# First full version: GNN layers by a dense edge-count matrix, then an LSTM over the nodes, in raw engine blocks with hand-placed semaphores

A Trainium2 kernel in raw Bass, reviewed for correctness before it was run.

## The reference

~~~python
import numpy as np
import jax
import jax.numpy as jnp
def _softmax(x, axis=-1):
    return jax.nn.softmax(x, axis=axis)
def _gelu(x):
    return jax.nn.gelu(x, approximate=True)
def _silu(x):
    return jax.nn.silu(x)
def _sigmoid(x):
    return jax.nn.sigmoid(x)
def _layernorm(x, axis=-1, eps=1e-05):
    m = jnp.mean(x, axis=axis, keepdims=True)
    v = jnp.var(x, axis=axis, keepdims=True)
    return (x - m) / jnp.sqrt(v + eps)
def _scatter_add(tgt, idx, src, axis=0):
    return tgt.at[idx].add(src)
def _segment_sum(src, seg, n):
    return jax.ops.segment_sum(src, seg, n)
kernel_name = 'mk_gnn_ffn_d1_gnn_r8_aaa181'
def setup_inputs(seed: int=0):
    np.random.seed(seed)
    _w = jnp.asarray
    def _rec_inputs():
        import jax
        import jax.numpy as jnp
        _gk = jax.random.key(seed)
        x = -6.415e-05 + 1 * jax.random.normal(jax.random.fold_in(_gk, 1), (1250, 512), jnp.float32)
        src = jax.random.randint(jax.random.fold_in(_gk, 2), (20000,), 0, 1250, jnp.int32)
        dst = jnp.minimum((1250 * jax.random.uniform(jax.random.fold_in(_gk, 3), (20000,)) ** 2.0).astype(jnp.int32), 9999)
        _o = jnp.argsort(dst, stable=True)
        src = src[_o]
        dst = dst[_o]
        return (x, src, dst)
    x, src, dst = _rec_inputs()
    def _L0_gnn_setup():
        import jax, jax.numpy as jnp
        import numpy as np
        N, E, D_IN, D_H = (2500, 40000, 512, 512)
        ALPHA = 0.1
        LAMBDA = 1.0
        def _gcn2_layer(h, h0, src, dst, norm, w1, w2, b, layer):
            beta = float(np.log(LAMBDA / layer + 1.0))
            x = h * norm
            agg = jax.ops.segment_sum(x[src], dst, num_segments=h.shape[0])
            agg = agg * norm
            f = agg * (1.0 - ALPHA)
            f0 = h0 * ALPHA
            rst = (1.0 - beta) * f + beta * (f @ w1) + (1.0 - beta) * f0 + beta * (f0 @ w2) + b
            return jax.nn.relu(rst)
        key = jax.random.key(seed)
        ks = jax.random.split(key, 12)
        feat = jax.random.normal(ks[0], (N, D_IN), dtype=jnp.float32)
        src = jax.random.randint(ks[1], (E,), 0, N, dtype=jnp.int32)
        dst = jax.random.randint(ks[2], (E,), 0, N, dtype=jnp.int32)
        s = 0.05
        fc_w = jax.random.normal(ks[3], (D_H, D_IN), dtype=jnp.float32) * s
        fc_b = jax.random.normal(ks[4], (D_H,), dtype=jnp.float32) * s
        w1_1 = jax.random.normal(ks[5], (D_H, D_H), dtype=jnp.float32) * s
        w2_1 = jax.random.normal(ks[6], (D_H, D_H), dtype=jnp.float32) * s
        b_1 = jax.random.normal(ks[7], (D_H,), dtype=jnp.float32) * s
        w1_2 = jax.random.normal(ks[8], (D_H, D_H), dtype=jnp.float32) * s
        w2_2 = jax.random.normal(ks[9], (D_H, D_H), dtype=jnp.float32) * s
        b_2 = jax.random.normal(ks[10], (D_H,), dtype=jnp.float32) * s
        return {'feat': feat, 'src': src, 'dst': dst, 'fc_w': fc_w, 'fc_b': fc_b, 'w1_1': w1_1, 'w2_1': w2_1, 'b_1': b_1, 'w1_2': w1_2, 'w2_2': w2_2, 'b_2': b_2}
    _L0_gnn_all = _L0_gnn_setup()
    _L0_gnn_in = {k: v for k, v in _L0_gnn_all.items() if k in ('fc_w', 'fc_b', 'w1_1', 'w2_1', 'b_1', 'w1_2', 'w2_2', 'b_2')}
    del _L0_gnn_all
    def _L0_ffn_setup():
        import jax, jax.numpy as jnp
        import numpy as np
        INPUT_SIZE = 512
        HIDDEN_SIZE = 512
        key = jax.random.key(seed)
        ks = jax.random.split(key, 9)
        B, T, I, H = (64, 512, INPUT_SIZE, HIDDEN_SIZE)
        scale = 1.0 / np.sqrt(I + H)
        x = jax.random.normal(ks[0], (B, T, I), dtype=jnp.float32)
        def lin(kw, kb):
            W = jax.random.uniform(kw, (I + H, H), minval=-scale, maxval=scale, dtype=jnp.float32)
            b = jax.random.uniform(kb, (H,), minval=-scale, maxval=scale, dtype=jnp.float32)
            return (W, b)
        W_f, b_f = lin(ks[1], ks[2])
        W_i, b_i = lin(ks[3], ks[4])
        W_c, b_c = lin(ks[5], ks[6])
        W_o, b_o = lin(ks[7], ks[8])
        return {'x': x, 'W_f': W_f, 'b_f': b_f, 'W_i': W_i, 'b_i': b_i, 'W_c': W_c, 'b_c': b_c, 'W_o': W_o, 'b_o': b_o}
    _L0_ffn_all = _L0_ffn_setup()
    _L0_ffn_in = {k: v for k, v in _L0_ffn_all.items() if k in ('W_f', 'b_f', 'W_i', 'b_i', 'W_c', 'b_c', 'W_o', 'b_o')}
    del _L0_ffn_all
    return {'x': x, 'src': src, 'dst': dst, 'L0_gnn_fc_w': _L0_gnn_in['fc_w'], 'L0_gnn_fc_b': _L0_gnn_in['fc_b'], 'L0_gnn_w1_1': _L0_gnn_in['w1_1'], 'L0_gnn_w2_1': _L0_gnn_in['w2_1'], 'L0_gnn_b_1': _L0_gnn_in['b_1'], 'L0_gnn_w1_2': _L0_gnn_in['w1_2'], 'L0_gnn_w2_2': _L0_gnn_in['w2_2'], 'L0_gnn_b_2': _L0_gnn_in['b_2'], 'L0_ffn_W_f': _L0_ffn_in['W_f'], 'L0_ffn_b_f': _L0_ffn_in['b_f'], 'L0_ffn_W_i': _L0_ffn_in['W_i'], 'L0_ffn_b_i': _L0_ffn_in['b_i'], 'L0_ffn_W_c': _L0_ffn_in['W_c'], 'L0_ffn_b_c': _L0_ffn_in['b_c'], 'L0_ffn_W_o': _L0_ffn_in['W_o'], 'L0_ffn_b_o': _L0_ffn_in['b_o']}
def reference(x, src, dst, L0_gnn_fc_w, L0_gnn_fc_b, L0_gnn_w1_1, L0_gnn_w2_1, L0_gnn_b_1, L0_gnn_w1_2, L0_gnn_w2_2, L0_gnn_b_2, L0_ffn_W_f, L0_ffn_b_f, L0_ffn_W_i, L0_ffn_b_i, L0_ffn_W_c, L0_ffn_b_c, L0_ffn_W_o, L0_ffn_b_o):
    import jax
    import jax.numpy as jnp
    def _L0_gnn_ref(feat, src, dst, fc_w, fc_b, w1_1, w2_1, b_1, w1_2, w2_2, b_2):
        import jax, jax.numpy as jnp
        import numpy as np
        N, E, D_IN, D_H = (2500, 40000, 512, 512)
        ALPHA = 0.1
        LAMBDA = 1.0
        def _gcn2_layer(h, h0, src, dst, norm, w1, w2, b, layer):
            beta = float(np.log(LAMBDA / layer + 1.0))
            x = h * norm
            agg = jax.ops.segment_sum(x[src], dst, num_segments=h.shape[0])
            agg = agg * norm
            f = agg * (1.0 - ALPHA)
            f0 = h0 * ALPHA
            rst = (1.0 - beta) * f + beta * (f @ w1) + (1.0 - beta) * f0 + beta * (f0 @ w2) + b
            return jax.nn.relu(rst)
        n = feat.shape[0]
        h = feat @ fc_w.T + fc_b
        deg = jax.ops.segment_sum(jnp.ones_like(dst, dtype=h.dtype), dst, num_segments=n)
        norm = jnp.clip(deg, 1.0, None) ** (-0.5)
        norm = norm[:, None]
        res = _gcn2_layer(h, h, src, dst, norm, w1_1, w2_1, b_1, layer=1)
        out = _gcn2_layer(res, h, src, dst, norm, w1_2, w2_2, b_2, layer=2)
        return out
    def _L0_ffn_ref(x, W_f, b_f, W_i, b_i, W_c, b_c, W_o, b_o):
        import jax, jax.numpy as jnp
        import numpy as np
        INPUT_SIZE = 512
        HIDDEN_SIZE = 512
        B, T, I = x.shape
        H = W_f.shape[1]
        h0 = jnp.zeros((B, H), dtype=x.dtype)
        c0 = jnp.zeros((B, H), dtype=x.dtype)
        def step(carry, x_t):
            h_prev, c_prev = carry
            combined = jnp.concatenate((x_t, h_prev), axis=1)
            f_t = jax.nn.sigmoid(combined @ W_f + b_f)
            i_t = jax.nn.sigmoid(combined @ W_i + b_i)
            c_tilde = jnp.tanh(combined @ W_c + b_c)
            c_t = f_t * c_prev + i_t * c_tilde
            o_t = jax.nn.sigmoid(combined @ W_o + b_o)
            h_t = o_t * jnp.tanh(c_t)
            return ((h_t, c_t), h_t)
        _, hs = jax.lax.scan(step, (h0, c0), jnp.swapaxes(x, 0, 1))
        return jnp.swapaxes(hs, 0, 1)
    x = x + _L0_gnn_ref(_layernorm(x, axis=-1), src, dst, L0_gnn_fc_w, L0_gnn_fc_b, L0_gnn_w1_1, L0_gnn_w2_1, L0_gnn_b_1, L0_gnn_w1_2, L0_gnn_w2_2, L0_gnn_b_2)
    x = x + _L0_ffn_ref(_layernorm(x, axis=-1)[None], L0_ffn_W_f, L0_ffn_b_f, L0_ffn_W_i, L0_ffn_b_i, L0_ffn_W_c, L0_ffn_b_c, L0_ffn_W_o, L0_ffn_b_o)[0]
    return x
_drawn_inputs = setup_inputs
def setup_inputs(seed=0):
    import zlib
    import numpy as np
    out = dict(_drawn_inputs(seed))
    spreads = {}
    factors = {'L0_gnn_fc_b': 3.595,
     'L0_gnn_w2_1': 5.481,
     'L0_gnn_b_1': 3.331,
     'L0_ffn_W_f': 4.816,
     'L0_ffn_b_f': 64.0,
     'L0_ffn_W_i': 2.897,
     'L0_ffn_b_i': 64.0,
     'L0_ffn_b_c': 7.274,
     'L0_ffn_W_o': 2.81,
     'L0_ffn_b_o': 61.563}
    for name, (base, spread) in spreads.items():
        noise = np.random.default_rng([zlib.crc32(name.encode()), seed]).standard_normal(out[name].shape)
        drawn = base * np.exp(spread * noise) if base else spread * noise
        out[name] = jnp.asarray(drawn.astype(out[name].dtype))
    for name, factor in factors.items():
        out[name] = (out[name] * factor).astype(out[name].dtype)
    return out
~~~

## The kernel

A first version; none has passed the check yet.

The kernel turns the edge list into a dense count matrix by multiplying bf16 one-hot rows, so that both graph aggregations become plain matmuls. Each layer's mixing terms are folded into its weights. The LSTM's input projections are computed for all nodes at once, and a hardware loop then runs the 1250 recurrent steps. One SBUF arena is reused across phases, and the eight PSUM banks rotate under one `filled` and one `emptied` semaphore each.

~~~python
from contextlib import ExitStack
import math
import concourse.bass as bass
from concourse import mybir
F32 = mybir.dt.float32
BF16 = mybir.dt.bfloat16
I32 = mybir.dt.int32
I16 = mybir.dt.int16
ALU = mybir.AluOpType
ACT = mybir.ActivationFunctionType
P = 128
BANKS = 8
BANK = 512
ALPHA = 0.1
LAMBDA = 1.0
EPS = 1e-5
def gnn_lstm_kernel(nc, x, src, dst, fc_w, fc_b, w1_1, w2_1, b_1, w1_2, w2_2, b_2,
                    W_f, b_f, W_i, b_i, W_c, b_c, W_o, b_o, out):
    N, D = x.shape
    E = src.shape[0]
    K = D // P
    R = 125
    T = N // R
    ET = E // R
    CT = 5
    CHUNKS = ET // CT
    G = 4 * K
    NBLK = [(a, min(BANK, N - a)) for a in range(0, N, BANK)]
    B = len(NBLK)
    assert T * R == N and ET * R == E and CHUNKS * CT == ET and CHUNKS % 2 == 0 and T % 2 == 0
    with ExitStack() as ctx:
        def sb(name, shape, dt=F32):
            return ctx.enter_context(nc.sbuf_tensor(name, shape, dt))
        def sem(name):
            return ctx.enter_context(nc.semaphore(name))
        X_AT = 0
        ROWS_AT = X_AT + T * D
        GW_AT = ROWS_AT + T * D
        A_AT = GW_AT + 6 * K * D
        COL_AT = A_AT + T * N
        END = COL_AT + 3 * K * N
        arena = sb("arena", [P, END])
        def region(at, n, parts=P):
            return arena[0:parts, at:at + n]
        xr = region(X_AT, T * D, R).rearrange("p (t d) -> p t d", t=T)
        rows = region(ROWS_AT, T * D, R).rearrange("p (t d) -> p t d", t=T)
        gw = [region(GW_AT + n * K * D, K * D).rearrange("p (k d) -> p k d", k=K) for n in range(6)]
        fcw, fct, w11, w21, w12, w22 = gw
        adj = region(A_AT, T * N, R).rearrange("p (t n) -> p t n", t=T)
        colA, h0T, aggT = [region(COL_AT + n * K * N, K * N).rearrange("p (k n) -> p k n", k=K)
                           for n in range(3)]
        OH = CT * N // 2
        hot = [[region(COL_AT + (2 * b + s) * OH, OH, R).bitcast(BF16).rearrange("p (t n) -> p t n", t=CT)
                for s in range(2)] for b in range(2)]
        AT = COL_AT + 4 * OH
        iota = region(AT, N // 2, R).bitcast(I16)
        edge_i = [region(AT + N // 2 + s * ET, ET, R).bitcast(I32) for s in range(2)]
        edge_f = [region(AT + N // 2 + (2 + s) * ET, ET, R) for s in range(2)]
        assert AT + N // 2 + 4 * ET <= END
        zT = region(ROWS_AT, G * N).rearrange("p (g n) -> p g n", g=G)
        WX_AT = COL_AT - G * D
        assert ROWS_AT + G * N <= WX_AT
        wx = region(WX_AT, G * D).rearrange("p (k g d) -> p k g d", k=K, g=4)
        wh = region(COL_AT + K * N, G * D).rearrange("p (k g d) -> p k g d", k=K, g=4)
        hT = region(WX_AT, K * N).rearrange("p (k n) -> p k n", k=K)
        ident = sb("ident", [P, P])
        ones = sb("ones", [P, P])
        norm_b = sb("norm_b", [P, N])
        norm_c = sb("norm_c", [P, T])
        bias_r = sb("bias_r", [3 * K + G, P])
        bias = sb("bias", [P, 3 * K + G])
        stats = sb("stats", [P, T, 6])
        mv = sb("mv", [P, T, 2])
        rstd = sb("rstd", [P, T])
        cell = sb("cell", [P, K])
        h_now = sb("h_now", [P, K])
        z_now = sb("z_now", [P, G])
        gates = sb("gates", [P, G])
        ig = sb("ig", [P, K])
        fc = sb("fc", [P, K])
        tc = sb("tc", [P, K])
        ps = ctx.enter_context(nc.psum_tensor("ps", [P, BANKS, BANK], F32))
        edges_in = sem("edges_in")
        x_in = sem("x_in")
        w_in = sem("w_in")
        bias_in = sem("bias_in")
        wx_in = sem("wx_in")
        wh_in = sem("wh_in")
        stored = sem("stored")
        consts = sem("consts")
        edges_f = sem("edges_f")
        hot_ready = sem("hot_ready")
        counted = sem("counted")
        added = sem("added")
        filled = [sem(f"filled{b}") for b in range(BANKS)]
        emptied = [sem(f"emptied{b}") for b in range(BANKS)]
        chained = sem("chained")
        stat_ready = sem("stat_ready")
        var_ready = sem("var_ready")
        std_ready = sem("std_ready")
        root_ready = sem("root_ready")
        norm_ready = sem("norm_ready")
        cell_step = sem("cell_step")
        hT_ready = sem("hT_ready")
        folded = sem("folded")
        h_ready = sem("h_ready")
        gates_ready = sem("gates_ready")
        z_ready = sem("z_ready")
        act_ready = sem("act_ready")
        c_ready = sem("c_ready")
        tc_ready = sem("tc_ready")
        ln_rows = sem("ln_rows")
        counts = {"bias": 1, "fct": K, "deg": B, "xT": T, "norm": 1, "h0": K * B, "h0r": T,
                  "agg1": K * B, "res1": K * B, "res1r": T, "agg2": K * B, "res2": K * B,
                  "res2r": T, "x2T": T, "z": G * B, "out": T}
        first, at = {}, 0
        for name, c in counts.items():
            first[name] = at
            at += c
        def bank(stage, i):
            return ps[:, (first[stage] + i) % BANKS, :]
        def wait_filled(eng, stage, i):
            n = first[stage] + i
            eng.wait_ge(filled[n % BANKS], n // BANKS + 1)
        def wait_emptied(eng, stage, i):
            n = first[stage] + i
            eng.wait_ge(emptied[n % BANKS], n // BANKS + 1)
        def wait_bank(eng, stage, i):
            n = first[stage] + i
            if n >= BANKS:
                eng.wait_ge(emptied[n % BANKS], n // BANKS)
        def fill(ins, stage, i):
            ins.then_inc(filled[(first[stage] + i) % BANKS], 1)
        def empty(ins, stage, i):
            ins.then_inc(emptied[(first[stage] + i) % BANKS], 1)
        block = ctx.enter_context(nc.Block())
        @block.sync
        def _(sp):
            for s, e in ((0, src), (1, dst)):
                sp.dma_start(edge_i[s], e.rearrange("(p t) -> p t", p=R)).then_inc(edges_in, 16)
            sp.dma_start(xr, x.rearrange("(t p) d -> p t d", p=R)).then_inc(x_in, 16)
            at = 0
            for b in (fc_b, b_1, b_2, b_f, b_i, b_o, b_c):
                sp.dma_start(bias_r[at:at + K, :], b.rearrange("(k p) -> k p", p=P)).then_inc(bias_in, 16)
                at += K
            for to, w in ((fcw, fc_w), (w11, w1_1), (w21, w2_1), (w12, w1_2), (w22, w2_2)):
                sp.dma_start(to, w.rearrange("(k p) d -> p k d", p=P)).then_inc(w_in, 16)
            for i in range(K * B - BANKS, K * B):
                wait_emptied(sp, "agg2", i)
            for g, w in enumerate((W_f, W_i, W_o, W_c)):
                sp.dma_start(wx[:, :, g, :], w[0:D, :].rearrange("(k p) d -> p k d", p=P)).then_inc(wx_in, 16)
            for i in range(K * B - BANKS, K * B):
                wait_emptied(sp, "res2", i)
            for g, w in enumerate((W_f, W_i, W_o, W_c)):
                sp.dma_start(wh[:, :, g, :], w[D:2 * D, :].rearrange("(k p) d -> p k d", p=P)).then_inc(wh_in, 16)
            out_v = out.rearrange("(t p) d -> p t d", p=R)
            for t in range(T):
                wait_emptied(sp, "out", t)
                sp.dma_start(out_v[:, t, :], xr[:, t, :]).then_inc(stored, 16)
            sp.wait_ge(stored, 16 * T)
        @block.gpsimd
        def _(pool):
            nc.gpsimd.iota(iota, [[1, N]], base=0, channel_multiplier=0).then_inc(consts, 1)
            nc.gpsimd.memset(ident[:, :], 0.0).then_inc(consts, 1)
            nc.gpsimd.memset(ones[:, :], 1.0).then_inc(consts, 1)
            pool.wait_ge(consts, 3)
            nc.gpsimd.affine_select(out=ident[:, :], in_=ident[:, :], compare_op=ALU.not_equal, fill=1.0,
                                    base=0, pattern=[[-1, P]], channel_multiplier=1).then_inc(consts, 1)
        @block.tensor
        def _(pe):
            def count_chunk(c, b):
                with pe.Fori(0, T // 2) as mp:
                    for half in range(2):
                        m = mp * 2 + half
                        pe.wait_ge(hot_ready, c + 1)
                        pe.wait_ge(added, c * T + m + 1)
                        for t in range(CT):
                            for n, (a, w) in enumerate(NBLK):
                                mm = nc.tensor.matmul(ps[0:R, B * half + n, 0:w],
                                                      hot[b][0][:, t, bass.ds(m * R, R)],
                                                      hot[b][1][:, t, a:a + w],
                                                      start=(t == 0), stop=(t == CT - 1))
                        mm.then_inc(counted, 1)
            with pe.Fori(0, CHUNKS // 2) as cp:
                count_chunk(cp * 2, 0)
                count_chunk(cp * 2 + 1, 1)
            pe.wait_ge(consts, 4)
            pe.wait_ge(added, CHUNKS * T + 2)
            pe.wait_ge(bias_in, 16 * 7)
            fill(nc.tensor.transpose(bank("bias", 0)[:, 0:3 * K + G], bias_r[:, :], ident[0:3 * K + G, 0:3 * K + G]),
                 "bias", 0)
            pe.wait_ge(w_in, 16 * 5)
            for o in range(K):
                for i in range(K):
                    mm = nc.tensor.transpose(bank("fct", o)[:, i * P:(i + 1) * P], fcw[:, o, i * P:(i + 1) * P],
                                             ident[:, :])
                fill(mm, "fct", o)
            for n, (a, w) in enumerate(NBLK):
                wait_bank(pe, "deg", n)
                for s in range(T):
                    mm = nc.tensor.matmul(bank("deg", n)[:, 0:w], ones[0:R, :], adj[:, s, a:a + w],
                                          start=(s == 0), stop=(s == T - 1))
                fill(mm, "deg", n)
            def to_columns(stage):
                for t in range(T):
                    wait_bank(pe, stage, t)
                    for k in range(K):
                        mm = nc.tensor.transpose(bank(stage, t)[:, k * R:(k + 1) * R],
                                                 rows[:, t, k * P:(k + 1) * P], ident[0:R, 0:R])
                    fill(mm, stage, t)
            def to_rows(stage, cols, ready):
                for i in ready:
                    wait_emptied(pe, *i)
                for t in range(T):
                    wait_bank(pe, stage, t)
                    for k in range(K):
                        mm = nc.tensor.transpose(bank(stage, t)[0:R, k * P:(k + 1) * P],
                                                 cols[:, k, t * R:(t + 1) * R], ident[:, :])
                    fill(mm, stage, t)
            def dense(stage, pairs):
                for f in range(K):
                    for n, (a, w) in enumerate(NBLK):
                        wait_bank(pe, stage, f * B + n)
                        for j, (wt, cols) in enumerate(pairs):
                            for k in range(K):
                                mm = nc.tensor.matmul(bank(stage, f * B + n)[:, 0:w], wt[:, k, f * P:(f + 1) * P],
                                                      cols[:, k, a:a + w], start=(j + k == 0),
                                                      stop=(j == len(pairs) - 1 and k == K - 1))
                        fill(mm, stage, f * B + n)
            def gather(stage, before):
                for f in range(K):
                    for n, (a, w) in enumerate(NBLK):
                        wait_bank(pe, stage, f * B + n)
                        for s in range(T):
                            if f + n == 0:
                                wait_emptied(pe, before, s)
                            mm = nc.tensor.matmul(bank(stage, f * B + n)[:, 0:w], rows[:, s, f * P:(f + 1) * P],
                                                  adj[:, s, a:a + w], start=(s == 0), stop=(s == T - 1))
                        fill(mm, stage, f * B + n)
            pe.wait_ge(ln_rows, T)
            to_columns("xT")
            wait_bank(pe, "norm", 0)
            pe.wait_ge(norm_ready, 1)
            for t in range(T):
                mm = nc.tensor.transpose(bank("norm", 0)[0:R, t:t + 1], norm_b[0:1, t * R:(t + 1) * R],
                                         ident[0:1, 0:1])
            fill(mm, "norm", 0)
            for t in range(T):
                wait_emptied(pe, "xT", t)
            dense("h0", [(fct, colA)])
            to_rows("h0r", h0T, [("h0", i) for i in range(K * B)])
            gather("agg1", "h0r")
            pe.wait_ge(folded, 4 * (1 + K))
            for i in range(K * B):
                wait_emptied(pe, "agg1", i)
            dense("res1", [(w11, aggT), (w21, h0T)])
            to_rows("res1r", colA, [("res1", i) for i in range(K * B)])
            gather("agg2", "res1r")
            for i in range(K * B):
                wait_emptied(pe, "agg2", i)
            dense("res2", [(w12, aggT), (w22, h0T)])
            to_rows("res2r", colA, [("res2", i) for i in range(K * B)])
            pe.wait_ge(ln_rows, 2 * T)
            to_columns("x2T")
            pe.wait_ge(wx_in, 16 * 4)
            for t in range(T):
                wait_emptied(pe, "x2T", t)
            for g in range(G):
                for n, (a, w) in enumerate(NBLK):
                    wait_bank(pe, "z", g * B + n)
                    for k in range(K):
                        mm = nc.tensor.matmul(bank("z", g * B + n)[:, 0:w],
                                              wx[:, k, g // K, (g % K) * P:(g % K + 1) * P],
                                              colA[:, k, a:a + w], start=(k == 0), stop=(k == K - 1))
                    fill(mm, "z", g * B + n)
            pe.wait_ge(wh_in, 16 * 4)
            for i in range(G * B - BANKS, G * B):
                wait_emptied(pe, "z", i)
            with pe.Fori(0, N) as t:
                pe.wait_ge(h_ready, t + 2)
                for g in range(G):
                    for k in range(K):
                        mm = nc.tensor.matmul(ps[:, 0, g:g + 1], wh[:, k, g // K, (g % K) * P:(g % K + 1) * P],
                                              h_now[:, k:k + 1], start=(k == 0), stop=(k == K - 1))
                mm.then_inc(gates_ready, 1)
            pe.wait_ge(hT_ready, N)
            to_rows("out", hT, [])
        @block.scalar
        def _(act):
            def roots(n):
                act.wait_ge(var_ready, n)
                nc.scalar.activation(rstd[0:R, :], rstd[0:R, :], ACT.Sqrt).then_inc(std_ready, 1)
            def columns_out(stage, to, func, b):
                for f in range(K):
                    for n, (a, w) in enumerate(NBLK):
                        wait_filled(act, stage, f * B + n)
                        empty(nc.scalar.activation(to[:, f, a:a + w], bank(stage, f * B + n)[:, 0:w], func,
                                                   bias=bias[:, b + f:b + f + 1]), stage, f * B + n)
            roots(1)
            for n in range(B):
                wait_emptied(act, "deg", n)
            nc.scalar.activation(norm_b[:, :], norm_b[:, :], ACT.Sqrt).then_inc(root_ready, 1)
            wait_emptied(act, "bias", 0)
            columns_out("h0", h0T, ACT.Identity, 0)
            columns_out("res1", colA, ACT.Relu, K)
            columns_out("res2", colA, ACT.Relu, 2 * K)
            roots(2)
            for t in range(T):
                wait_filled(act, "x2T", t)
                empty(nc.scalar.copy(colA[:, :, t * R:(t + 1) * R],
                                     bank("x2T", t)[:, 0:K * R].rearrange("p (k r) -> p k r", k=K)), "x2T", t)
            for g in range(0, G, 2):
                for n, (a, w) in enumerate(NBLK):
                    wait_filled(act, "z", g * B + n)
                    empty(nc.scalar.activation(zT[:, g, a:a + w], bank("z", g * B + n)[:, 0:w], ACT.Identity,
                                               bias=bias[:, 3 * K + g:3 * K + g + 1]), "z", g * B + n)
            with act.Fori(0, N) as t:
                act.wait_ge(z_ready, t + 1)
                nc.scalar.activation(gates[:, 0:3 * K], z_now[:, 0:3 * K], ACT.Sigmoid).then_inc(act_ready, 1)
                nc.scalar.activation(gates[:, 3 * K:G], z_now[:, 3 * K:G], ACT.Tanh).then_inc(act_ready, 1)
                act.wait_ge(c_ready, t + 1)
                nc.scalar.activation(tc[:, :], cell[:, :], ACT.Tanh).then_inc(tc_ready, 1)
        @block.vector
        def _(dve):
            link_n = [0]
            def link(ins):
                link_n[0] += 1
                ins.then_inc(chained, 1)
                dve.wait_ge(chained, link_n[0])
            def hot_rows(c, b):
                for s in range(2):
                    for t in range(CT):
                        ins = nc.vector.tensor_scalar(hot[b][s][:, t, :], iota,
                                                      edge_f[s][:, bass.ds(c * CT + t, 1)], None, ALU.is_equal)
                ins.then_inc(hot_ready, 1)
            def add_counts(c):
                with dve.Fori(0, T // 2) as mp:
                    for half in range(2):
                        m = mp * 2 + half
                        dve.wait_ge(counted, c * T + m + 1)
                        to = adj[:, bass.ds(m, 1), :].rearrange("p o n -> p (o n)")
                        got = ps[0:R, B * half:B * half + B, :].rearrange("p b n -> p (b n)")[:, 0:N]
                        nc.vector.tensor_tensor(to, to, got, ALU.add).then_inc(added, 1)
            def normalize(n):
                for t in range(T):
                    nc.vector.bn_stats(stats[0:R, t, :], xr[:, t, :]).then_inc(stat_ready, 1)
                dve.wait_ge(stat_ready, T * n)
                for t in range(T):
                    ins = nc.vector.bn_aggr(mv[0:R, t, :], stats[0:R, t, :])
                link(ins)
                nc.vector.tensor_scalar(rstd[0:R, :], mv[0:R, :, 1], EPS, None, ALU.add).then_inc(var_ready, 1)
                dve.wait_ge(std_ready, n)
                link(nc.vector.reciprocal(rstd[0:R, :], rstd[0:R, :]))
                for t in range(T):
                    nc.vector.tensor_scalar(rows[:, t, :], xr[:, t, :], mv[0:R, t, 0:1], rstd[0:R, t:t + 1],
                                            ALU.subtract, ALU.mult).then_inc(ln_rows, 1)
            def rows_out(stage):
                for t in range(T):
                    wait_filled(dve, stage, t)
                    empty(nc.vector.tensor_scalar(rows[:, t, :], bank(stage, t)[0:R, :], norm_c[0:R, t:t + 1],
                                                  None, ALU.mult), stage, t)
            def sums_out(stage):
                for f in range(K):
                    for n, (a, w) in enumerate(NBLK):
                        wait_filled(dve, stage, f * B + n)
                        empty(nc.vector.scalar_tensor_tensor(
                            out=aggT[:, f, a:a + w], in0=bank(stage, f * B + n)[:, 0:w], scalar=1.0 - ALPHA,
                            in1=norm_b[:, a:a + w], op0=ALU.mult, op1=ALU.mult), stage, f * B + n)
            dve.wait_ge(edges_in, 32)
            for s in range(2):
                nc.vector.tensor_copy(edge_f[s], edge_i[s]).then_inc(edges_f, 1)
            for s in range(2):
                nc.vector.memset(adj[:, s * T // 2:(s + 1) * T // 2, :], 0.0).then_inc(added, 1)
            dve.wait_ge(consts, 3)
            dve.wait_ge(edges_f, 2)
            hot_rows(0, 0)
            dve.wait_ge(x_in, 16)
            normalize(1)
            dve.wait_ge(added, 2)
            with dve.Fori(0, CHUNKS // 2 - 1) as cp:
                hot_rows(cp * 2 + 1, 1)
                add_counts(cp * 2)
                hot_rows(cp * 2 + 2, 0)
                add_counts(cp * 2 + 1)
            hot_rows(CHUNKS - 1, 1)
            add_counts(CHUNKS - 2)
            add_counts(CHUNKS - 1)
            wait_filled(dve, "bias", 0)
            empty(nc.vector.tensor_copy(bias[:, :], bank("bias", 0)[:, 0:3 * K + G]), "bias", 0)
            for o in range(K):
                wait_filled(dve, "fct", o)
                empty(nc.vector.tensor_copy(fct[:, :, o * P:(o + 1) * P],
                                            bank("fct", o).rearrange("p (k d) -> p k d", k=K)), "fct", o)
            for n, (a, w) in enumerate(NBLK):
                wait_filled(dve, "deg", n)
                empty(nc.vector.tensor_scalar(norm_b[:, a:a + w], bank("deg", n)[:, 0:w], 1.0, None, ALU.max),
                      "deg", n)
            dve.wait_ge(root_ready, 1)
            nc.vector.reciprocal(norm_b[:, :], norm_b[:, :]).then_inc(norm_ready, 1)
            for t in range(T):
                wait_filled(dve, "xT", t)
                empty(nc.vector.tensor_copy(colA[:, :, t * R:(t + 1) * R],
                                            bank("xT", t)[:, 0:K * R].rearrange("p (k r) -> p k r", k=K)), "xT", t)
            wait_filled(dve, "norm", 0)
            ins = nc.vector.tensor_copy(norm_c[0:R, :], bank("norm", 0)[0:R, 0:T])
            empty(ins, "norm", 0)
            wait_emptied(dve, "norm", 0)
            dve.wait_ge(w_in, 16 * 5)
            n = 0
            for layer, pair in ((1, (w11, w21)), (2, (w12, w22))):
                beta = math.log(LAMBDA / layer + 1.0)
                for w, c in zip(pair, (1.0, ALPHA)):
                    nc.vector.tensor_scalar(w, w, c * beta, None, ALU.mult).then_inc(folded, 1)
                    n += 1
                    dve.wait_ge(folded, n)
                    for k in range(K):
                        d = w[:, k, k * P:(k + 1) * P]
                        nc.vector.scalar_tensor_tensor(out=d, in0=ident[:, :], scalar=c * (1.0 - beta), in1=d,
                                                       op0=ALU.mult, op1=ALU.add).then_inc(folded, 1)
                        n += 1
            dve.wait_ge(norm_ready, 1)
            rows_out("h0r")
            sums_out("agg1")
            rows_out("res1r")
            sums_out("agg2")
            for t in range(T):
                wait_filled(dve, "res2r", t)
                empty(nc.vector.tensor_tensor(xr[:, t, :], xr[:, t, :], bank("res2r", t)[0:R, :], ALU.add),
                      "res2r", t)
            for t in range(T):
                wait_emptied(dve, "res2r", t)
            normalize(2)
            for g in range(1, G, 2):
                for n, (a, w) in enumerate(NBLK):
                    wait_filled(dve, "z", g * B + n)
                    empty(nc.vector.tensor_scalar(zT[:, g, a:a + w], bank("z", g * B + n)[:, 0:w],
                                                  bias[:, 3 * K + g:3 * K + g + 1], None, ALU.add),
                          "z", g * B + n)
            nc.vector.memset(cell[:, :], 0.0).then_inc(h_ready, 1)
            nc.vector.memset(h_now[:, :], 0.0).then_inc(h_ready, 1)
            dve.wait_ge(h_ready, 2)
            for i in range(G * B - BANKS, G * B):
                wait_emptied(dve, "z", i)
            with dve.Fori(0, N) as t:
                dve.wait_ge(gates_ready, t + 1)
                z_t = zT[:, :, bass.ds(t, 1)].rearrange("p g o -> p (g o)")
                nc.vector.tensor_tensor(z_now[:, :], z_t, ps[:, 0, 0:G], ALU.add).then_inc(z_ready, 1)
                dve.wait_ge(act_ready, t * 2 + 2)
                nc.vector.tensor_tensor(ig[:, :], gates[:, K:2 * K], gates[:, 3 * K:G], ALU.mult).then_inc(cell_step, 1)
                nc.vector.tensor_tensor(fc[:, :], gates[:, 0:K], cell[:, :], ALU.mult).then_inc(cell_step, 1)
                dve.wait_ge(cell_step, t * 2 + 2)
                nc.vector.tensor_tensor(cell[:, :], ig[:, :], fc[:, :], ALU.add).then_inc(c_ready, 1)
                dve.wait_ge(tc_ready, t + 1)
                dve.wait_ge(c_ready, t + 1)
                nc.vector.tensor_tensor(h_now[:, :], gates[:, 2 * K:3 * K], tc[:, :], ALU.mult).then_inc(h_ready, 1)
                h_t = hT[:, :, bass.ds(t, 1)].rearrange("p k o -> p (k o)")
                nc.vector.tensor_tensor(h_t, gates[:, 2 * K:3 * K], tc[:, :], ALU.mult).then_inc(hT_ready, 1)
            for t in range(T):
                wait_filled(dve, "out", t)
                empty(nc.vector.tensor_tensor(xr[:, t, :], xr[:, t, :], bank("out", t)[0:R, :], ALU.add), "out", t)
_INS = ["x", "src", "dst", "L0_gnn_fc_w", "L0_gnn_fc_b", "L0_gnn_w1_1", "L0_gnn_w2_1", "L0_gnn_b_1",
        "L0_gnn_w1_2", "L0_gnn_w2_2", "L0_gnn_b_2", "L0_ffn_W_f", "L0_ffn_b_f", "L0_ffn_W_i", "L0_ffn_b_i",
        "L0_ffn_W_c", "L0_ffn_b_c", "L0_ffn_W_o", "L0_ffn_b_o"]
def kernel(**inputs):
    import numpy as np
    import concourse.bacc as bacc
    from concourse import mybir as mb
    from concourse.bass_utils import run_bass_kernel_spmd
    nc = bacc.Bacc("TRN2", target_bir_lowering=False, num_devices=1)
    arrays, args = {}, []
    for name in _INS:
        a = np.ascontiguousarray(inputs[name])
        arrays[f"in_{name}"] = a
        args.append(nc.dram_tensor(f"in_{name}", a.shape, mb.dt.from_np(a.dtype), kind="ExternalInput").ap())
    out = nc.dram_tensor("out_0", inputs["x"].shape, mb.dt.float32, kind="ExternalOutput").ap()
    gnn_lstm_kernel(nc, *args, out)
    return run_bass_kernel_spmd(nc, [arrays], core_ids=[0]).results[0]["out_0"]
~~~

## The check

The check is the build for the chip, then a run in the instruction-level simulator with its race detector on. The run must end, and the outputs must be finite and agree with the reference within bounds. The ways it can end:

A. it passes
B. a data race: two accesses to the same memory (SBUF, PSUM or DRAM) that nothing orders, a PSUM bank conflict among them
C. a semaphore race: a wait that different increments can meet, or an increment or clear that is not ordered with a wait and can change what the wait sees
D. deadlock or hang: instructions wait on each other for ever, whether the build finds the cycle, the simulator stops, or the run times out
E. NaN or inf turns up in an output or on the way
F. wrong values: finite, but they differ from the reference by more than the check allows
G. a read of memory that was never written or still holds another tile's data, or an access out of bounds
H. the build refuses the kernel: no space, an operand or instruction that the hardware rules do not allow, or a check of the builder such as low-precision accumulation
I. the chip stops the program with an error

## The review, before the run

Sizes: N=1250, R=125, T=10, K=4, ET=160, CHUNKS=32, G=16, B=3. All asserts hold.

**SBUF space.** The arena is 50028 fp32, or 200112 bytes per partition. The small tensors bring the total to about 207.6 KB. The Trainium skill (SBUF page) gives about 208 KiB (212,992 bytes) usable, so it fits narrowly.

**Arena reuse.**
- `zT` spans 5120..25120, `wx` 26836..35028, `colA` 35028..40028 and `wh` 40028..48220. None of these overlap.
- `wx` lands on `adj` after the last eight `agg2` empties. `wh` lands on `h0T`/`aggT` after the last eight `res2` empties. Each set covers all eight banks.
- `hT` overlays `wx`. DVE first waits for z empties 40..47, so every z matmul has finished.
- One-hot buffers, iota and edges end at 48793, below END. They are overwritten only after DVE has waited for all 320 `counted` increments.

**Count loop.** Let q = c*T+m. PE waits `added >= q+1`. With two memset increments this means add q-2 is done, and q-2 was the last user of that half's banks. DVE reads banks 0–2 or 3–5 only after `counted >= q+1`. `hot_rows(c, b)` follows the adds of chunk c-2, whose `counted` waits come after the last read of that buffer in chunk c-2. `hot_ready` reaches 32. The three interleaved accumulation groups sit in different banks. The bias transpose waits for `added` = 322.

**Bank rotation.** The stages start at 0, 1, 5, 8, 18, 19, 31, 41, 53, 65, 75, 87, 99, 109, 119 and 167. Spot checks:
- `norm` n=18 needs `emptied[2] >= 2`, supplied by n=2 and n=10.
- `out` n=167 needs `emptied[7] >= 20`, and bank 7 has exactly 20 earlier uses.
- `out` n=168 needs `emptied[0] >= 21`, and bank 0 has 21.

ACT and DVE both increment `emptied`, but each refill waits for the previous empty, so increments cannot change places.

**LSTM loop.**
- `h_ready` starts at 2 from the memsets, and step t waits t+2.
- `act_ready` and `cell_step` rise by two per trip and are waited at 2t+2.
- `cell` is read again only after `c_ready`, and rewritten only after `tc_ready`.
- `z_now` is rewritten after both activations, and `h_now` after `gates_ready`.
- The `hT` write reads `gates` and `tc` with no wait of its own. The next DVE instruction's `z_ready` covers it by queue order.
- Sixteen groups in bank 0 run one after another. Each start clears bits, not data.

**Same-engine reads after writes on DVE.** These are covered by `link`, `stat_ready`, `folded`, `edges_f`, `added`, `norm_ready`, `h_ready`, `cell_step`, `c_ready`, own-`emptied` waits or a round trip through PE or ACT. `ident` needs `consts` 4; DVE gets it through the bias fill.

**DMA semaphores.** Every wait is for the full total: 32, 16, 112, 80, 64, 64 and 160.

**Deadlock.** `normalize(1)` needs only ACT's `roots(1)`, which comes first there. PE's xT fills 8 and 9 need DVE, which needs `root_ready` from ACT and the deg fills. All of these come earlier.

**Values.**
- Source and destination one-hots use the same edge order. Counts are exact in fp32 PSUM, and iota values up to 1249 are exact.
- The folded weights are c*(beta*w + (1-beta)*I) with c = 1 or 0.1, which matches the reference.
- Gate order f, i, o, c agrees among biases, `wx`, `wh` and `gates`.
- `fct` is correctly transposed. Population variance and eps match the reference.

**Uninitialised reads.** Every PSUM and SBUF slice read lies inside what was written: 1250 of 1536 count columns, 500 of 512 transpose columns, and 125 partitions of `rows` and `adj`.

**Least trust.** The build is the weakest point. `edge_f[s][:, bass.ds(c * CT + t, 1)]` is a pointer scalar at a register-held address. `iota` writes int16, and the dynamic slices are rearranged. No index exceeds its bound (30*5+4 = 154 < 160), but operand legality cannot be closed from the code alone. A smaller doubt is 80,000 small recurrent matmuls against a run-time limit.

Chances: A 62%, B 6%, C 3%, D 6%, E 2%, F 5%, G 2%, H 13%, I 1%.

Forecast: A

## The result

The version passed the check.

## Why

The version passed, so the build took the operand forms and the run ended without a reported race, a non-finite value or an out-of-bounds difference. The reasons below are read from the code. No earlier try and no run with a part left out is shown.

**Count loop.** Let q = c*T + m. Two memsets raise `added` to 2, and each add raises it by one. `pe.wait_ge(added, c * T + m + 1)` therefore means that add q-2 is done. That add was the last reader of the half (banks 0–2 or 3–5) that PE is about to write. With `c * T + m`, only add q-3 would be guaranteed, and PE could overwrite banks that add q-2 still reads. With `c * T + m + 3`, PE would wait for add q, which itself waits for PE: a deadlock. Both variants are not run.

**Open accumulation groups.** In a chunk the loop over `NBLK` sits inside the loop over `t`, so three groups are open at once. They are safe because `B * half + n` gives each its own bank. The Trainium skill (PSUM page) says that a start clears the written-bits of the whole bank in the quadrants written. Two of these groups in one bank would lose partial sums. The 16 gate groups do share bank 0, but each finishes before the next starts, and a start clears bits, not data.

**Arena reuse.** `wx` (26836..35028) lies on the tail of `adj`. SP loads it only after the waits over `range(K * B - BANKS, K * B)` on "agg2", which cover the last agg2 use of each of the eight banks. `wh` lies on `h0T` and `aggT`, and waits the same way on "res2". Waiting on "res1" instead would let the load overwrite `h0T` while res2 still needs it (not run).

**Bank 0 outside the rotation.** The recurrence uses bank 0 without touching `emptied`. Before it, z entries 40..47 must be empty. Inside it, `pe.wait_ge(h_ready, t + 2)` holds step t until the previous `h_now` is written, which comes after the previous read of bank 0. After it, the counter gives no help: "out" entry 1 is n=168 and needs `emptied[0] >= 21`, already met before the loop. What orders that refill is `pe.wait_ge(hT_ready, N)`, met only after the last trip's `hT` write, which follows the last bank read on DVE.

**Recurrence.** `act_ready` and `cell_step` rise by two per trip and are waited at `t * 2 + 2`. The wait on `act_ready` has to cover both activations, because `ig` reads a Sigmoid part and the Tanh part, and `fc` reads a Sigmoid part.

**Values.** Edge counts are small integers, exact in fp32, and the one-hots hold only 0 and 1. The folded weights equal c*(beta*w + (1-beta)*I). The order f, i, o, c is the same for the biases, `wx`, `wh` and `gates`.

**Not settled.** One pass does not show which waits are necessary, how near the outputs came to the bounds, or how much of the simulator's run-time allowance was used.

## On a chip

Accuracy is open: the Trainium skill (ScalarE page) describes Sigmoid, Tanh and Sqrt as table approximations with nonzero error, and here Sigmoid and Tanh feed a 1250-step recurrence. Whether the simulator reproduces those tables bit for bit is not shown. Nothing shown gives a chip run or a run time.

## The review in hindsight

The forecast was right. The deciding steps were the count-loop arithmetic (`added >= q+1` means that add q-2 is done) and the arena addresses worked out in numbers with the waits in front of the `wx` and `wh` overlays. Those closed two candidate faults, a PSUM race in the counting and a weight load onto data still in use. The largest remaining chance, 13% on the build, went to register-held pointer scalars, an int16 iota and rearranged dynamic slices; the pass shows that the build accepted them.

At least one ordering was left without an argument. The spot check "`out` n=168 needs `emptied[0] >= 21`, and bank 0 has 21" is correct arithmetic, but those 21 empties are all done before the recurrence, which then uses bank 0 for 1250 trips outside the counters. The check thus says nothing about the last read of bank 0 in the loop. The line that does is `pe.wait_ge(hT_ready, N)`, which the review did not name. The conclusion stood.

## What to carry to other kernels

Where banks rotate under counters, list every use of a bank that bypasses the counters, and find the separate wait that orders it on the way in and on the way out; a counter wait that was already satisfied before such a use proves nothing about it. For a double-buffered loop, turn each threshold into "which earlier iteration is surely done" and check that it is no earlier than the last user of that half. When a loop nest keeps several accumulation groups open, check that no two share a bank and quadrant, since a start clears the bits of the whole bank there.
